# A change to a kernel

A Trainium2 kernel in Tile. Each change is traced through the code before it is run; then its result is given, and at the end why.

## The inputs

The reference program's inputs, by name, type and shape:

~~~text
x: float32 [16, 1024, 256]
adj: int32 [1024, 1024]
L0_gnn_mlp1_w: float32 [256, 512]
L0_gnn_mlp1_b: float32 [512]
L0_gnn_mlp2_w: float32 [512, 256]
L0_gnn_mlp2_b: float32 [256]
L0_gnn_W_fc: float32 [512, 512]
L0_gnn_a_fc: float32 [1024, 1]
L0_gnn_W_hand: float32 [256, 256]
L0_gnn_a_hand: float32 [512, 1]
L1_gnn_W: float32 [256, 256]
L1_gnn_a: float32 [512, 1]
~~~

## The kernel

This version passes the check below. Parts that the changes do not touch are left out, as marked.

~~~python
from contextlib import ExitStack
import concourse.bass as bass
import concourse.tile as tile
from concourse import mybir
from concourse._compat import with_exitstack
from concourse.masks import make_identity
F32 = mybir.dt.float32
BF16 = mybir.dt.bfloat16
I32 = mybir.dt.int32
U8 = mybir.dt.uint8
AF = mybir.ActivationFunctionType
OP = mybir.AluOpType
AX = mybir.AxisListType
PSUM = bass.MemoryType.PSUM
P = 128
HALF = 512
BIG = 1.0e30
EPS = 1e-5
SLOPE_A = 0.2
SLOPE_B = 0.01
from functools import partial
# ... lines 22 to 25 left out
def fast_path(ctx: ExitStack, tc: tile.TileContext, alarm, x, adj, w1, b1, w2, b2, w_fc, a_fc,
              w_hand, a_hand, w_l1, a_l1, out):
    nc = tc.nc
    NB, N, F = x.shape
    H = w1.shape[1]
    NT = N // P
    FC = F // P
    HC = H // P
    NH = N // HALF
    TH = HALF // P
    R = H + 2
    K = H + 1
    const = ctx.enter_context(tc.tile_pool(name="const", bufs=1))
    big = ctx.enter_context(tc.tile_pool(name="big", bufs=1))
    work = ctx.enter_context(tc.tile_pool(name="work", bufs=2))
    small = ctx.enter_context(tc.tile_pool(name="small", bufs=3))
    psum = ctx.enter_context(tc.tile_pool(name="psum", bufs=1, space=PSUM))
    dram = ctx.enter_context(tc.tile_pool(name="dram", bufs=1, space=bass.MemoryType.DRAM))
    def mm_psum(name):
        return psum.tile([P, HALF], F32, tag="mm", name=name, bufs=4)
# ... lines 46 to 49 left out
    def load_x(b, name):
        xt = big.tile([P, NT, F], F32, tag="x", name=f"{name}_{b}", bufs=2)
        nc.sync.dma_start(xt, x[b].rearrange("(t p) f -> p t f", p=P))
        return xt
# ... lines 54 to 64 left out
    nc.gpsimd.affine_select(out=upto, in_=upto, pattern=[[1, P]], compare_op=OP.is_ge, fill=0.0,
                            base=0, channel_multiplier=-1)
    after = const.tile([P, P], F32, name="after")
# ... lines 68 to 70 left out
    b1_sb = const.tile([P, HC], F32, name="b1_sb")
# ... lines 72 to 76 left out
    def attention_weight(src, vec, kc, fo, parts, name):
        per = fo // parts
        extra = 2 // parts
        lo = 0 if parts == 2 else extra
        t = const.tile([P, kc, parts, per + extra], F32, name=name)
        for g in range(parts):
            nc.sync.dma_start(
                t[:, :, g, lo:lo + per],
                src[:, g * per:(g + 1) * per].rearrange("(c p) f -> p c f", p=P))
        a_bc = big.tile([P, 2, fo], F32, tag="seq", name=name + "_a", bufs=2)
        nc.sync.dma_start(a_bc.rearrange("p s f -> p (s f)"), broadcast_rows(vec, 2 * fo))
        for s in range(2):
            col = t[:, :, s, per] if parts == 2 else t[:, :, 0, s]
            for c in range(kc):
                acc = small.tile([P, 2], F32, tag="wacc", name="wacc")
                for g in range(parts):
                    junk = work.tile([P, HALF], F32, tag="e1", name="wjunk")
                    nc.vector.scalar_tensor_tensor(
                        junk[:, :per], t[:, c, g, lo:lo + per], 1.0,
                        a_bc[:, s, g * per:(g + 1) * per], op0=OP.mult, op1=OP.mult,
                        accum_out=acc[:, g:g + 1])
                if parts == 2:
                    nc.vector.tensor_add(col[:, c:c + 1], acc[:, 0:1], acc[:, 1:2])
                else:
                    nc.vector.tensor_copy(col[:, c:c + 1], acc[:, 0:1])
        return t
    wfc_sb = attention_weight(w_fc, a_fc, HC, H, 2, "wfc_sb")
    w2_sb = const.tile([P, HC, F], F32, name="w2_sb")
# ... lines 105 to 111 stand in the diff
    nc.vector.memset(zero, 0.0)
    for k in range(2):
        for s in range(2):
            nc.sync.dma_start(fine_d[k][N:N + 1, s * K:(s + 1) * K], zero)
            nc.sync.dma_start(coarse_d[k][s * P:s * P + 1, s * K:(s + 1) * K], zero)
    edge = const.tile([P, NT, N], U8, name="edge")
    trouble = const.tile([P, 2], F32, name="trouble")
    nc.vector.memset(trouble, 0.0)
    def build_masks(t):
        valid = work.tile([P, N], BF16, tag="e1", name="valid")
        low = small.tile([P, NH + 1], F32, tag="low", name="low")
        for h in range(NH):
            a_t = work.tile([P, HALF], I32, tag="e2", name="adj_t")
            nc.sync.dma_start(a_t, adj[t * P:(t + 1) * P, h * HALF:(h + 1) * HALF])
            nc.vector.tensor_scalar(valid[:, h * HALF:(h + 1) * HALF], a_t, 0.0, None, op0=OP.is_gt)
            nc.vector.tensor_reduce(low[:, h:h + 1], a_t, AX.X, OP.min)
        nc.vector.tensor_reduce(low[:, NH:], valid, AX.X, OP.max)
        nc.vector.tensor_scalar(low[:, NH:], low[:, NH:], 0.5, None, op0=OP.subtract)
        none = small.tile([P, 1], F32, tag="none", name="none")
        nc.vector.tensor_scalar(none, low[:, NH:], 0.0, None, op0=OP.is_lt)
        nc.vector.tensor_scalar(valid, valid, none, None, op0=OP.max)
        bad = small.tile([P, NH + 1], F32, tag="bad", name="bad")
        nc.vector.tensor_scalar(bad, low, 0.0, None, op0=OP.is_lt)
        for h in range(NH + 1):
            nc.vector.tensor_max(trouble[:, 0:1], trouble[:, 0:1], bad[:, h:h + 1])
        pt = psum.tile([P, NT, P], BF16, tag="tr", name="mask_ps", bufs=2)
        for j in range(NT):
# ... lines 139 to 147 stand in the diff
    def row_broadcast(dst, col):
        for u in range(len(col)):
            nc.tensor.transpose(dst[:, u * P:(u + 1) * P], col[u].to_broadcast([P, P]), ident)
    class Norm:
        def __init__(self, get_x, b, which):
            self.get_x, self.name = get_x, f"{which}_{b}"
            self.mv = self.hT = None
        def stats(self, t):
            if self.mv is None:
                self.mv = small.tile([P, NT, nc.vector.BN_AGGR_DIM], F32, tag="mv",
                                     name=f"mv{self.name}")
                self.rstd = small.tile([P, NT], F32, tag="rstd", name=f"rstd{self.name}")
            st = small.tile([P, nc.vector.BN_STATS_DIM], F32, tag="stats", name="stats")
            nc.vector.bn_stats(st, self.get_x()[:, t, :])
            nc.vector.bn_aggr(self.mv[:, t, :], st)
        def root(self, h):
            r = self.rstd[:, h * TH:(h + 1) * TH]
            nc.gpsimd.tensor_scalar_add(r, self.mv[:, h * TH:(h + 1) * TH, 1], EPS)
            nc.gpsimd.tensor_tensor(r, r, power[:, :TH], OP.pow)
        def turn(self, t):
            h, u = divmod(t, TH)
            if self.hT is None:
                self.hT = big.tile([P, FC, N], F32, tag="hT", name=f"hT{self.name}", bufs=2)
# ... lines 171 to 178 left out
            if u == TH - 1:
# ... lines 180 to 182 left out
        def stats_steps(self, h):
            return [partial(self.stats, t) for t in half(h)] + [partial(self.root, h)]
        def turn_steps(self, h):
            return [partial(self.turn, t) for t in half(h)]
    def half(h):
        return range(h * TH, (h + 1) * TH)
    class Masked:
        def __init__(self, get_hT, w_sb, slope, b, which):
            self.get_hT, self.w_sb, self.slope, self.name = get_hT, w_sb, slope, f"{which}_{b}"
            self.hm = None
            self.att = {}
            self.out = {}
        def project(self, t):
            if self.hm is None:
                self.hm = big.tile([P, NT, 2 + F + 1], F32, tag="hm", name=f"hm{self.name}",
                                   bufs=1)
                nc.gpsimd.memset(self.hm[:, :, 2 + F:], 1.0)
            ps = mm_psum(f"p{self.name}_{t}")
# ... lines 201 to 210 left out
        def vectors(self):
            slope = self.slope
            f1, f2 = self.hm[:, :, 0], self.hm[:, :, 1]
            ext_ps = tr_psum(f"extps{self.name}")
            row_broadcast(ext_ps[:, :2 * P], cols(self.ext))
            top = small.tile([P, 4], F32, tag="top", name=f"top{self.name}")
            nc.vector.tensor_reduce(top[:, 0:1], ext_ps[:, :P], AX.X, OP.max)
            nc.vector.tensor_reduce(top[:, 1:2], ext_ps[:, P:2 * P], AX.X, OP.min)
            g = small.tile([P, NT], F32, tag="g", name=f"g{self.name}")
            nc.vector.tensor_scalar(g, f1, top[:, 0:1], 0.0, op0=OP.add, op1=OP.max)
            nc.vector.tensor_scalar(top[:, 2:3], top[:, 0:1], slope - 1.0, None, op0=OP.mult)
            nc.vector.tensor_scalar(top[:, 3:4], top[:, 0:1], -slope, None, op0=OP.mult)
            nc.vector.scalar_tensor_tensor(trouble[:, 1:2], top[:, 0:1], top[:, 1:2],
                                           trouble[:, 1:2], op0=OP.subtract, op1=OP.max)
            self.qwd = qwd = small.tile([P, 3, NT], F32, tag="qwd", name=f"qwd{self.name}")
            nc.scalar.activation(qwd[:, 0, :], g, AF.Exp, scale=slope - 1.0)
            nc.scalar.activation(qwd[:, 1, :], f2, AF.Exp, bias=top[:, 2:3], scale=1.0 - slope)
            nc.scalar.activation(qwd[:, 2, :], f2, AF.Exp, bias=top[:, 3:4], scale=slope)
            nc.vector.tensor_scalar_max(qwd[:, 1, :], qwd[:, 1, :], W_MIN)
            nc.vector.tensor_scalar_max(qwd[:, 2, :], qwd[:, 2, :], D_MIN)
        def row(self):
            rows_ps = bc_psum(f"rowsps{self.name}")
            row_broadcast(rows_ps, cols(self.qwd[:, 0, :]))
            self.rows = work.tile([P, N], F32, tag="rows", name=f"rows{self.name}")
            nc.scalar.copy(self.rows, rows_ps)
# ... lines 236 to 253 stand in the diff
            ps, name = self.out[t], f"{self.name}_{t}"
            rec = small.tile([P, 1], F32, tag="rec1", name=f"rec{name}")
            nc.vector.reciprocal(rec, ps[:, F:F + 1])
            e = self.e = work.tile([P, F], F32, tag="e2", name=f"e{name}")
            nc.vector.tensor_scalar(e, ps[:, :F], rec, 0.0, op0=OP.mult, op1=OP.min)
            pos = work.tile([P, F], F32, tag="e1", name=f"pos{name}")
            nc.scalar.activation(pos, ps[:, :F], AF.Relu, scale=rec)
            nc.scalar.activation(e, e, AF.Exp)
            nc.scalar.activation(e, e, AF.Exp, bias=neg1)
            nc.gpsimd.tensor_add(pos, pos, o_nat[:, t, :])
            nc.gpsimd.tensor_add(e, e, pos)
            self.out[t] = e
        def update(self, t, xt):
            nc.vector.scalar_tensor_tensor(xt[:, t, :], self.out[t], 0.0, xt[:, t, :], op0=OP.max,
                                           op1=OP.add)
    class Gnn1(Masked):
        def finish(self, t, xt, b):
            ps = self.out[t]
            rec = small.tile([P, 1], F32, tag="rec1", name=f"rec{self.name}_{t}")
# ... lines 273 to 279 stand in the diff
    class Dense:
        def __init__(self, b):
# ... lines 282 to 287 stand in the diff
                self.resT = big.tile([P, HC, N], F32, tag="resT", name=f"resT_{self.b}", bufs=2)
            ps = mm_psum(f"m1_{self.b}_{h}_{c}")
            for kc in range(FC):
                nc.tensor.matmul(ps, lhsT=w1_sb[:, kc, c * P:(c + 1) * P],
                                 rhs=hT[:, kc, h * HALF:(h + 1) * HALF],
                                 start=(kc == 0), stop=(kc == FC - 1))
            nc.scalar.activation(self.resT[:, c, h * HALF:(h + 1) * HALF], ps, AF.Relu,
                                 bias=b1_sb[:, c:c + 1])
        def project(self, t, g):
            if self.h_nat is None:
                self.h_nat = big.tile([P, NT, 2, F + 1], F32, tag="seq", name=f"hnat_{self.b}",
                                      bufs=2)
                self.fs = small.tile([P, 2, NT], F32, tag="fs", name=f"fs_{self.b}")
            ps = mm_psum(f"h_{self.b}_{t}_{g}")
            for kc in range(HC):
                nc.tensor.matmul(ps[:, :F + 1], lhsT=self.resT[:, kc, t * P:(t + 1) * P],
                                 rhs=wfc_sb[:, kc, g, :], start=(kc == 0), stop=(kc == HC - 1))
            nc.scalar.copy(self.h_nat[:, t, g, :], ps[:, :F + 1])
            if g == 0:
                nc.gpsimd.tensor_copy(self.fs[:, 0, t:t + 1], self.h_nat[:, t, 0, F:])
                nc.gpsimd.memset(self.h_nat[:, t, 0, F:], 1.0)
        def row(self):
            b = self.b
# ... lines 311 to 315 left out
            self.r2 = work.tile([P, N], F32, tag="rows", name=f"r2_{b}")
            nc.scalar.copy(self.r2, r2_ps)
            ext_ps = tr_psum(f"extdps_{b}")
            row_broadcast(ext_ps[:, :P], [ext])
            self.top = small.tile([P, 3], F32, tag="topd", name=f"topd_{b}")
            nc.vector.tensor_reduce(self.top[:, 0:1], ext_ps[:, :P], AX.X, OP.max)
            nc.vector.tensor_scalar(self.top[:, 1:2], self.top[:, 0:1], -1.0, None, op0=OP.mult)
            nc.vector.tensor_scalar(self.top[:, 2:3], self.top[:, 0:1], -SLOPE_A, None,
                                    op0=OP.mult)
            self.ranks = small.tile([P, 3, NT], F32, tag="rank", name=f"rank_{b}")
            nc.gpsimd.memset(self.ranks[:, 0, :], 0.0)
            self.place = small.tile([P, NT], I32, tag="place", name=f"place_{b}")
        def rank(self, t):
            r2, rank = self.r2, self.ranks
            s = self.fs[:, 1, t:t + 1]
            junk = work.tile([P, N], U8, tag="junk", name=f"junk_{self.b}_{t}", bufs=1)
            if t:
                nc.vector.tensor_scalar(junk[:, :t * P], r2[:, :t * P], s, None, op0=OP.is_le,
                                        op1=OP.add, accum_out=rank[:, 0, t:t + 1])
            nc.vector.tensor_scalar(junk[:, t * P:], r2[:, t * P:], s, None, op0=OP.is_lt,
                                    op1=OP.add, accum_out=rank[:, 1, t:t + 1])
            nc.vector.scalar_tensor_tensor(junk[:, t * P:(t + 1) * P], r2[:, t * P:(t + 1) * P], s,
                                           after, op0=OP.is_equal, op1=OP.mult,
                                           accum_out=rank[:, 2, t:t + 1])
            nc.vector.scalar_tensor_tensor(self.place[:, t:t + 1], rank[:, 0, t:t + 1],
                                           rank[:, 1, t:t + 1], rank[:, 2, t:t + 1], op0=OP.add,
# ... lines 342 to 351 stand in the diff
            nc.vector.tensor_scalar(self.q, f1, self.top[:, 0:1], 0.0, op0=OP.add, op1=OP.max)
            nc.scalar.activation(self.q, self.q, AF.Exp, scale=SLOPE_A - 1.0)
            self.signs = small.tile([P, NT], F32, tag="signs", name=f"signs_{self.b}")
        def sign(self, t):
            junk = work.tile([P, N], mybir.dt.int8, tag="junk2", name=f"junk2_{self.b}_{t}",
                             bufs=1)
            nc.scalar.activation(junk, self.r2, AF.Sign, bias=self.fs[:, 0, t:t + 1],
                                 accum_out=self.signs[:, t:t + 1])
        def count(self):
            self.k = k = small.tile([P, 2, NT], I32, tag="k", name=f"k_{self.b}")
            nc.vector.tensor_scalar(k[:, 0, :], self.signs, -0.5, N / 2, op0=OP.mult, op1=OP.add)
# ... lines 363 to 369 stand in the diff
            nc.scalar.activation(self.bd[:, 0, :], xs[:, :, K], AF.Exp, bias=self.top[:, 1:2],
                                 scale=1.0)
            nc.scalar.activation(self.bd[:, 1, :], xs[:, :, K], AF.Exp, bias=self.top[:, 2:3],
                                 scale=SLOPE_A)
            self.tt = big.tile([P, NT, K], F32, tag="seq", name=f"tt_{b}", bufs=2)
            self.all_t = work.tile([P, K], F32, tag="all", name=f"all_{b}", bufs=1)
            nc.gpsimd.memset(self.tt[:, 0, :], 0.0)
        def sum_before(self, r):
            xs, bd, tt = self.xs, self.bd, self.tt
            if r == 0:
                nc.vector.tensor_scalar(tt[:, 1, :], xs[:, 0, :K], bd[:, 1, 0:1], None, op0=OP.mult)
            else:
                nc.vector.scalar_tensor_tensor(tt[:, r + 1, :] if r + 1 < NT else self.all_t,
                                               xs[:, r, :K], bd[:, 1, r:r + 1], tt[:, r, :],
                                               op0=OP.mult, op1=OP.add)
        def write_before(self):
            nc.sync.dma_start(fine_d[self.b % 2][:N, :K].rearrange("(p r) f -> p r f", p=P),
                              self.tt)
        def sum_behind(self, r):
            xs, bd = self.xs, self.bd
            if r == NT - 1:
                nc.vector.tensor_scalar(xs[:, r, :K], xs[:, r, :K], bd[:, 0, r:r + 1], None,
                                        op0=OP.mult)
            else:
                nc.vector.scalar_tensor_tensor(xs[:, r, :K], xs[:, r, :K], bd[:, 0, r:r + 1],
                                               xs[:, r + 1, :K], op0=OP.mult, op1=OP.add)
        def write_behind(self):
            nc.sync.dma_start(fine_d[self.b % 2][:N, K:].rearrange("(p r) f -> p r f", p=P),
                              self.xs[:, :, :K])
        def carry(self, s):
            lhsT, total = ((upto, self.all_t), (after, self.xs[:, 0, :]))[s]
            carry = work.tile([P, K], F32, tag="carry", name=f"carry_{self.b}_{s}", bufs=2)
            for lo, n in ((0, F + 1), (F + 1, F)):
                ps = mm_psum(f"carry_{self.b}_{s}_{lo}")
                nc.tensor.matmul(ps[:, :n], lhsT=lhsT, rhs=total[:, lo:lo + n], start=True,
                                 stop=True)
                nc.scalar.copy(carry[:, lo:lo + n], ps[:, :n])
            coarse = coarse_d[self.b % 2]
            nc.sync.dma_start(coarse[:P, K:] if s else coarse[1:P + 1, :K], carry)
        def gather(self, h, coarse, u):
            if h not in self.got:
                self.got[h] = big.tile([P, TH, 2 * K], F32, tag="seq", name=f"got_{self.b}_{h}",
                                       bufs=2)
            t = h * TH + u
# ... lines 414 to 418 left out
        def share(self, h):
            got = self.got[h]
            qh = self.q[:, h * TH:(h + 1) * TH]
            self.den = den = small.tile([P, 2, TH], F32, tag="den", name=f"den_{self.b}_{h}")
# ... lines 423 to 426 left out
        def mean(self, h, u):
            got, den, name = self.got[h], self.den, f"{self.b}_{h}_{u}"
            part = work.tile([P, K], F32, tag="part", name=f"part_{name}")
            nc.scalar.activation(part, got[:, u, :K], AF.Copy, scale=den[:, 1, u:u + 1])
            hp = self.hps[u] = work.tile([P, K], F32, tag="hp", name=f"hp_{name}", bufs=TH)
            nc.vector.scalar_tensor_tensor(hp, got[:, u, K:], den[:, 0, u:u + 1], part,
                                           op0=OP.mult, op1=OP.add)
        def merge(self, h, c):
            ps = self.ps = tr_psum(f"hpT_{self.b}_{h}_{c}")
            lo = c * P + (c >= HC // 2)
            for u in range(TH):
                nc.tensor.transpose(ps[:, u * P:(u + 1) * P], self.hps[u][:, lo:lo + P], ident)
# ... lines 439 to 447 left out
        def merge_steps(self, h):
            def step(c):
                if c:
                    last = self.e
                if c < HC:
# ... lines 453 to 455 left out
            return [partial(step, c) for c in range(HC + 1)]
        def mlp2(self, h, c):
            if self.oT is None:
                self.oT = big.tile([P, FC, N], F32, tag="hT", name=f"oT_{self.b}", bufs=2)
            ps = mm_psum(f"m2_{self.b}_{h}_{c}")
            for kc in range(HC):
                nc.tensor.matmul(ps, lhsT=w2_sb[:, kc, c * P:(c + 1) * P],
                                 rhs=self.resT[:, kc, h * HALF:(h + 1) * HALF],
                                 start=(kc == 0), stop=(kc == HC - 1))
            nc.scalar.activation(self.oT[:, c, h * HALF:(h + 1) * HALF], ps, AF.Relu,
                                 bias=b2_sb[:, c:c + 1])
        def natural(self, q):
            if self.o_nat is None:
                self.o_nat = big.tile([P, NT, F], F32, tag="onat", name=f"onat_{self.b}", bufs=1)
# ... lines 470 to 474 left out
                                        self.oT[:, c, t * P:(t + 1) * P], ident)
            nc.scalar.activation(self.o_nat[:, 2 * q:2 * q + 2, :],
                                 ps.rearrange("p (u f) -> p u f", u=2), AF.Identity, bias=neg1)
    PERIOD = 142.0
    xn = {0: x_first}
    xs = {}
    norm1, norm2, dense, gnn0, gnn1 = {}, {}, {}, {}, {}
    def load_first(b):
        xn[b] = load_x(b, "xn")
    def load_again(b):
        xs[b] = load_x(b, "x")
    for b in range(NB):
        dense[b] = Dense(b)
        norm1[b] = Norm(lambda b=b: xn[b], b, 0)
        norm2[b] = Norm(lambda b=b: xs[b], b, 1)
        gnn0[b] = Gnn0(lambda b=b: dense[b].oT, wh_sb, SLOPE_A, b, "a")
        gnn1[b] = Gnn1(lambda b=b: norm2[b].hT, wl_sb, SLOPE_B, b, "b")
    def each(f, *ranges):
        out = [()]
        for r in ranges:
            out = [o + (i,) for o in out for i in r]
        return [partial(f, *o) for o in out]
    def first_norm(t0, b):
# ... lines 498 to 505 stand in the diff
        for lo, hi, first, last in spans:
# ... lines 507 to 534 stand in the diff
            at(t0 + 118 + 10.5 * h, t0 + 125 + 10.5 * h, each(d.mlp2, [h], range(FC)))
            at(t0 + 125 + 10.5 * h, t0 + 128.5 + 10.5 * h, each(gnn0[b].project, half(h)))
        at(t0 + 139.2, t0 + 139.2, [gnn0[b].extremes])
        at(t0 + 139.3, t0 + 139.9, each(d.natural, range(NT // 2)))
    def weigh_first(t0, b):
# ... lines 540 to 585 stand in the diff
        base = b * PERIOD
        weigh_first(base, b)
        masked_first(base, b)
        masked_second(base, b)
        if b + 1 < NB:
            dense_begin(base, b + 1)
            dense_sums(base, b + 1)
# ... lines 593 to 599 stand in the diff
        for _, _, step in sorted(table, key=lambda entry: entry[:2]):
            step()
    nc.vector.tensor_scalar(trouble[:, 1:2], trouble[:, 1:2], SPREAD, None, op0=OP.is_gt)
    nc.vector.tensor_max(trouble[:, 0:1], trouble[:, 0:1], trouble[:, 1:2])
    all_ps = tr_psum("all_ps")
    row_broadcast(all_ps[:, :P], [trouble[:, 0:1]])
    nc.vector.tensor_reduce(trouble[:, 1:2], all_ps[:, :P], AX.X, OP.max)
    nc.vector.tensor_copy(alarm, trouble[0:1, 1:2])
@with_exitstack
def general_path(ctx: ExitStack, tc: tile.TileContext, x, adj, w1, b1, w2, b2, w_fc, a_fc,
                  w_hand, a_hand, w_l1, a_l1, out):
    nc = tc.nc
    NB, N, F = x.shape
    H = w1.shape[1]
    NT = N // P
    FC = F // P
    HC = H // P
    NH = N // HALF
    TH = HALF // P
    const = ctx.enter_context(tc.tile_pool(name="const", bufs=1))
    big = ctx.enter_context(tc.tile_pool(name="big", bufs=1))
    work = ctx.enter_context(tc.tile_pool(name="work", bufs=2))
    small = ctx.enter_context(tc.tile_pool(name="small", bufs=3))
    psum = ctx.enter_context(tc.tile_pool(name="psum", bufs=1, space=PSUM))
    def mm_psum(name):
        return psum.tile([P, HALF], F32, tag="mm", name=name, bufs=4)
# ... lines 626 to 629 left out
    def load_x(b):
        xt = big.tile([P, NT, F], F32, tag="x", name=f"x_{b}", bufs=2)
        nc.sync.dma_start(xt, x[b].rearrange("(t p) f -> p t f", p=P))
        return xt
# ... lines 634 to 646 left out
    b1_sb = const.tile([P, HC], F32, name="b1_sb")
# ... lines 648 to 652 left out
    def attention_weight(src, vec, kc, fo, parts, first, name):
# ... lines 654 to 659 left out
        a_bc = big.tile([P, 2, fo], F32, tag="hnat", name=name + "_a", bufs=1)
# ... lines 661 to 676 left out
    wfc_sb = attention_weight(w_fc, a_fc, HC, H, 2, 1, "wfc_sb")
    w2_sb = const.tile([P, HC, F], F32, name="w2_sb")
# ... lines 679 to 681 left out
    valid = [const.tile([P, NT, N], U8, name=f"valid{k}") for k in range(2)]
    masked = [const.tile([P, NT, N], U8, name=f"masked{k}") for k in range(2)]
    empty = [const.tile([P, NT], F32, name=f"empty{k}") for k in range(2)]
    def build_masks(t):
        for h in range(NH):
            a_t = work.tile([P, HALF], I32, tag="w", name="adj_t")
            nc.sync.dma_start(a_t, adj[t * P:(t + 1) * P, h * HALF:(h + 1) * HALF])
            for k, cmp in enumerate((OP.is_gt, OP.not_equal)):
                nc.vector.tensor_scalar(valid[k][:, t, h * HALF:(h + 1) * HALF], a_t, 0.0, None,
                                        op0=cmp)
        for k in range(2):
# ... lines 693 to 696 left out
            miss = work.tile([P, N], BF16, tag="e1", name="miss")
# ... lines 698 to 703 left out
    def norm_transpose(xt, b, which):
        stats = small.tile([P, NT, nc.vector.BN_STATS_DIM], F32, tag="stats", name="stats")
        mv = small.tile([P, NT, nc.vector.BN_AGGR_DIM], F32, tag="mv", name="mv")
        for t in range(NT):
            nc.vector.bn_stats(stats[:, t, :], xt[:, t, :])
            nc.vector.bn_aggr(mv[:, t, :], stats[:, t, :])
# ... lines 710 to 712 left out
        hT = big.tile([P, FC, N], F32, tag="hT", name=f"hT{which}_{b}", bufs=2)
        for h in range(NH):
            ps = [tr_psum(f"nt{which}_{b}_{h}_{c}") for c in range(FC)]
            for u in range(TH):
                t = h * TH + u
                hn = work.tile([P, F], F32, tag="hn", name=f"hn{which}_{b}_{t}")
                nc.vector.tensor_scalar(hn, xt[:, t, :], mv[:, t, 0:1], rstd[:, t:t + 1],
# ... lines 720 to 728 left out
    def cols(t2d, first=0, n=None):
        n = t2d.shape[1] if n is None else n
        return [t2d[:, first + u:first + u + 1] for u in range(n)]
    def dense_attention(h_nat, b, resT):
# ... lines 733 to 741 left out
        nc.scalar.activation(bd[:, 0, :], f2, AF.Exp, bias=top[:, 1:2], scale=1.0)
        nc.scalar.activation(bd[:, 1, :], f2, AF.Exp, bias=top[:, 2:3], scale=SLOPE_A)
# ... lines 744 to 751 left out
        for h in range(NH):
            rows_ps = bc_psum(f"rows_{b}_{h}")
            row_broadcast(rows_ps[:, 0, :], cols(ac[:, 0, :], h * TH, TH))
            row_broadcast(rows_ps[:, 1, :], cols(ac[:, 1, :], h * TH, TH))
            rows = work.tile([P, 2, HALF], F32, tag="rows", name=f"rowsd_{b}_{h}")
            nc.scalar.copy(rows, rows_ps)
            att = []
            part = work.tile([P, HALF], F32, tag="part", name=f"part_{b}_{h}", bufs=1)
            for j in range(NT):
                w = work.tile([P, HALF], F32, tag="w", name=f"wd_{b}_{h}_{j}")
                nc.scalar.activation(w, rows[:, 1, :], AF.Copy, scale=bd[:, 1, j:j + 1])
                a_t = big.tile([P, HALF], F32, tag="att", name=f"attd_{b}_{h}_{j}", bufs=16)
                nc.vector.scalar_tensor_tensor(a_t, rows[:, 0, :], bd[:, 0, j:j + 1], w,
                                               op0=OP.mult, op1=OP.max)
                if j == 1:
                    nc.vector.tensor_add(part, att[0], a_t)
                elif j > 1:
                    nc.vector.tensor_add(part, part, a_t)
                att.append(a_t)
            accs = {}
            def products(c):
                accs[c] = mm_psum(f"acc_{b}_{h}_{c}")
                lo = 1 + (c % 2) * P
                for j in range(NT):
                    nc.tensor.matmul(accs[c], lhsT=h_nat[:, j, c // 2, lo:lo + P], rhs=att[j],
# ... lines 777 to 779 left out
            for u in range(TH):
                nc.tensor.matmul(sums[:, u:u + 1], lhsT=part[:, u * P:(u + 1) * P], rhs=ones,
                                 start=True, stop=True)
            rec = small.tile([P, TH], F32, tag="rec", name=f"rec_{b}_{h}")
            nc.vector.reciprocal(rec, sums[:, :TH])
# ... lines 785 to 788 left out
            for c in range(HC):
# ... lines 790 to 800 left out
    def project(hT, w_sb, kc, name):
        t_out = big.tile([P, NT, 2 + F + 1], F32, tag="hm", name=name, bufs=1)
        nc.gpsimd.memset(t_out[:, :, 2 + F:], 1.0)
        for t in range(NT):
            ps = mm_psum(f"{name}_{t}")
# ... lines 806 to 810 left out
    def masked_attention(hm, k, slope, name, finish):
# ... lines 812 to 818 left out
        g = work.tile([P, N], F32, tag="g", name=f"g_{name}", bufs=1)
        nc.scalar.activation(g, r2f, AF.Identity, bias=lift[:, 1:2])
        mx = small.tile([P, NT], F32, tag="mx", name=f"mx_{name}")
        for t in range(NT):
            junk = work.tile([P, N], BF16, tag="junk", name=f"junk_{name}_{t}", bufs=1)
# ... lines 824 to 835 left out
        for h in range(NH):
            rows_ps = bc_psum(f"rowsps_{name}_{h}")
            row_broadcast(rows_ps[:, 0, :], cols(uv[:, 0, :], h * TH, TH))
            row_broadcast(rows_ps[:, 1, :], cols(uv[:, 1, :], h * TH, TH))
            rows = work.tile([P, 2, HALF], F32, tag="rows", name=f"rows_{name}_{h}")
            nc.scalar.copy(rows, rows_ps)
            att = []
            for j in range(NT):
                w = work.tile([P, HALF], F32, tag="w", name=f"w_{name}_{h}_{j}")
                nc.scalar.activation(w, rows[:, 1, :], AF.Identity, bias=sf2[:, j:j + 1])
                a_t = big.tile([P, HALF], F32, tag="att", name=f"att_{name}_{h}_{j}", bufs=16)
                nc.vector.scalar_tensor_tensor(a_t, rows[:, 0, :], hm[:, j, 1:2], w, op0=OP.add,
                                               op1=OP.max)
                nc.vector.scalar_tensor_tensor(a_t, masked[k][:, j, h * HALF:(h + 1) * HALF], -BIG,
                                               a_t, op0=OP.mult, op1=OP.min)
                nc.scalar.activation(a_t, a_t, AF.Exp)
                att.append(a_t)
            for u in range(TH):
                ps = mm_psum(f"o_{name}_{h}_{u}")
                for j in range(NT):
                    nc.tensor.matmul(ps[:, :F + 1], lhsT=att[j][:, u * P:(u + 1) * P],
                                     rhs=hm[:, j, 2:], start=(j == 0), stop=(j == NT - 1))
                finish(h * TH + u, ps)
    def mlp1(hT, b):
        resT = big.tile([P, HC, N], F32, tag="resT", name=f"resT_{b}", bufs=1)
        for h in range(NH):
            for c in range(HC):
                ps = mm_psum(f"m1_{b}_{h}_{c}")
# ... lines 864 to 870 left out
    def fc_tile(b):
        return big.tile([P, NT, 2, F + 1], F32, tag="hnat", name=f"hnat_{b}", bufs=1)
    def project_fc(resT, h_nat, b, tiles):
        for t in tiles:
            for g in range(2):
                ps = mm_psum(f"h_{b}_{t}_{g}")
                for kc in range(HC):
                    nc.tensor.matmul(ps[:, :F + 1], lhsT=resT[:, kc, t * P:(t + 1) * P],
                                     rhs=wfc_sb[:, kc, g, :], start=(kc == 0), stop=(kc == HC - 1))
                nc.scalar.copy(h_nat[:, t, g, :], ps[:, :F + 1])
    def mlp2(resT, b):
        oT = big.tile([P, FC, N], F32, tag="hT", name=f"oT_{b}", bufs=2)
        for h in range(NH):
            for c in range(FC):
                ps = mm_psum(f"m2_{b}_{h}_{c}")
                for kc in range(HC):
                    nc.tensor.matmul(ps, lhsT=w2_sb[:, kc, c * P:(c + 1) * P],
                                     rhs=resT[:, kc, h * HALF:(h + 1) * HALF],
                                     start=(kc == 0), stop=(kc == HC - 1))
                nc.scalar.activation(oT[:, c, h * HALF:(h + 1) * HALF], ps, AF.Relu,
                                     bias=b2_sb[:, c:c + 1])
        hm = project(oT, wh_sb, FC, f"hm0_{b}")
        o_nat = big.tile([P, NT, F], F32, tag="onat", name=f"onat_{b}", bufs=1)
        for q in range(NT // 2):
# ... lines 895 to 900 left out
            nc.scalar.activation(o_nat[:, 2 * q:2 * q + 2, :],
                                 ps.rearrange("p (u f) -> p u f", u=2), AF.Identity, bias=neg1)
        return hm, o_nat
    def finish_gnn0(xt, o_nat, b):
        def finish(t, ps):
            rec = small.tile([P, 1], F32, tag="rec1", name=f"rec0_{b}_{t}")
            nc.vector.reciprocal(rec, ps[:, F:F + 1])
            e = work.tile([P, F], F32, tag="e2", name=f"e0_{b}_{t}")
            nc.vector.tensor_scalar(e, ps[:, :F], rec, 0.0, op0=OP.mult, op1=OP.min)
            pos = work.tile([P, F], F32, tag="e1", name=f"pos_{b}_{t}")
            nc.scalar.activation(pos, ps[:, :F], AF.Relu, scale=rec)
            nc.scalar.activation(e, e, AF.Exp)
            nc.scalar.activation(e, e, AF.Exp, bias=neg1)
            nc.gpsimd.tensor_add(pos, pos, o_nat[:, t, :])
            nc.gpsimd.tensor_add(e, e, pos)
            nc.vector.scalar_tensor_tensor(xt[:, t, :], e, 0.0, xt[:, t, :], op0=OP.max, op1=OP.add)
        return finish
    def finish_gnn1(xt, b):
        def finish(t, ps):
            rec = small.tile([P, 1], F32, tag="rec1", name=f"rec1_{b}_{t}")
            nc.vector.reciprocal(rec, ps[:, F:F + 1])
            r = work.tile([P, F], F32, tag="e1", name=f"r_{b}_{t}")
            nc.scalar.activation(r, ps[:, :F], AF.Relu, scale=rec)
            nc.gpsimd.tensor_add(xt[:, t, :], xt[:, t, :], r)
            if t % TH == TH - 1:
                t0 = t - TH + 1
                nc.sync.dma_start(out[b, t0 * P:(t + 1) * P, :].rearrange("(t p) f -> p t f", p=P),
                                  xt[:, t0:t + 1, :])
        return finish
# ... lines 930 to 932 left out
    for b in range(NB):
        xt, more = x_next, b + 1 < NB
# ... lines 935 to 940 left out
        hm, o_nat = mlp2(resT, b)
        if more:
            resT = mlp1(norm_transpose(x_next, b + 1, 0), b + 1)
        masked_attention(hm, 0, SLOPE_A, f"a_{b}", finish_gnn0(xt, o_nat, b))
# ... lines 945 to 947 left out
        hm = project(norm_transpose(xt, b, 1), wl_sb, FC, f"hm1_{b}")
        if more:
            project_fc(resT, h_nat, b + 1, range(NT // 2, NT))
        masked_attention(hm, 1, SLOPE_B, f"b_{b}", finish_gnn1(xt, b))
def two_layer_gat(tc, *args):
    nc = tc.nc
    with tc.tile_pool(name="alarm", bufs=1) as pool:
        alarm = pool.tile([1, 1], I32, name="alarm")
        fast_path(tc, alarm, *args)
        with tc.If(nc.values_load(alarm[0:1, 0:1], min_val=0, max_val=1,
                                  skip_runtime_bounds_check_because="it is 0 or 1") > 0):
# ... lines 959 to 961 left out
def kernel(**inputs):
# ... lines 963 to 967 left out
    for name in _INS:
        a = _np.ascontiguousarray(inputs[name])
        arrays[f"in_{name}_dram"] = a
        args.append(nc.dram_tensor(f"in_{name}_dram", a.shape, mybir.dt.from_np(a.dtype),
                                   kind="ExternalInput").ap())
    args.append(nc.dram_tensor("out_0_dram", inputs['x'].shape, F32, kind="ExternalOutput").ap())
# ... lines 974 to 977 left out
~~~

## The check

Each version is built for the chip and then run in the instruction-level simulator with its race detector on. The run must end, and the outputs must be finite and agree with the reference within bounds. A version can fail by a data race, a semaphore race, a deadlock, NaN or inf, wrong values, a read of memory that it has not written, or a refusal by the build. The simulator fills memory that was never written with NaN and refuses most reads of bytes that still belong to an earlier tile. Tile gives a tile its slot at its first write; tiles of one tag take their slots in the order in which the code first writes them, while other ready work may be reordered; a deadlock over slots is found when the kernel is built.

## Change 1, to the kernel above

~~~diff
--- before.py
+++ after.py
@@ -105,7 +105,7 @@
     nc.sync.dma_start(w2_sb, w2.rearrange("(c p) o -> p c o", p=P))
     wh_sb = attention_weight(w_hand, a_hand, FC, F, 1, "wh_sb")
     wl_sb = attention_weight(w_l1, a_l1, FC, F, 1, "wl_sb")
-    sorted_d = [dram.tile([N, R], F32, name=f"sorted{k}") for k in range(2)]
+    sorted_d = [nc.dram_tensor(f"sorted{k}", [N, R], F32, kind="Internal").ap() for k in range(2)]
     fine_d = [dram.tile([N + 1, 2 * K], F32, name=f"fine{k}") for k in range(2)]
     coarse_d = [dram.tile([P + 1, 2 * K], F32, name=f"coarse{k}") for k in range(2)]
     zero = work.tile([1, K], F32, tag="carry", name="zero", bufs=2)
@@ -139,9 +139,16 @@
             nc.tensor.transpose(pt[:, j, :], valid[:, j * P:(j + 1) * P], ident16)
         nc.vector.tensor_copy(edge[:, :, t * P:(t + 1) * P], pt)
     table = []
+    PAIR = 2 * P
+    NQ = N // PAIR
+    ATT = 16
     def at(lo, hi, steps):
         for i, step in enumerate(steps):
             table.append((lo + (hi - lo) * i / len(steps), len(table), step))
+    def wait_for(later, earlier, reason):
+        tc.add_manual_dep(later.ins, earlier.ins.name,
+                          mybir.DependencyInfo(mybir.DependencyClass.Sync,
+                                               mybir.DependencyReason.DATA), reason=reason)
     def cols(t2d, first=0, n=None):
         n = t2d.shape[1] if n is None else n
         return [t2d[:, first + u:first + u + 1] for u in range(n)]
@@ -236,18 +243,19 @@
         def scale(self, j):
             nc.scalar.activation(self.hm[:, j, 2:], self.hm[:, j, 2:], AF.Copy,
                                  scale=self.qwd[:, 2, j:j + 1])
-        def weight(self, h, j):
-            a_t = big.tile([P, HALF], F32, tag="att", name=f"att{self.name}_{h}_{j}", bufs=12)
-            nc.vector.scalar_tensor_tensor(a_t, self.rows[:, h * HALF:(h + 1) * HALF],
+        def weight(self, q, j):
+            a_t = big.tile([P, PAIR], F32, tag="att", name=f"att{self.name}_{q}_{j}", bufs=ATT)
+            nc.vector.scalar_tensor_tensor(a_t, self.rows[:, q * PAIR:(q + 1) * PAIR],
                                            self.qwd[:, 1, j:j + 1],
-                                           edge[:, j, h * HALF:(h + 1) * HALF], op0=OP.max,
+                                           edge[:, j, q * PAIR:(q + 1) * PAIR], op0=OP.max,
                                            op1=OP.mult)
-            self.att[h, j] = a_t
-        def product(self, t):
-            h, u = divmod(t, TH)
-            ps = self.out[t] = mm_psum(f"o{self.name}_{t}")
-            for j in range(NT):
-                nc.tensor.matmul(ps[:, :F + 1], lhsT=self.att[h, j][:, u * P:(u + 1) * P],
+            self.att[q, j] = a_t
+        def product(self, q, j):
+            for t in (2 * q, 2 * q + 1):
+                if j == 0:
+                    self.out[t] = mm_psum(f"o{self.name}_{t}")
+                nc.tensor.matmul(self.out[t][:, :F + 1],
+                                 lhsT=self.att[q, j][:, (t % 2) * P:(t % 2 + 1) * P],
                                  rhs=self.hm[:, j, 2:], start=(j == 0), stop=(j == NT - 1))
     class Gnn0(Masked):
         def finish(self, t, o_nat):
@@ -273,7 +281,7 @@
             nc.vector.reciprocal(rec, ps[:, F:F + 1])
             r = work.tile([P, F], F32, tag="e1", name=f"r{self.name}_{t}")
             nc.scalar.activation(r, ps[:, :F], AF.Relu, scale=rec)
-            nc.gpsimd.tensor_add(xt[:, t, :], xt[:, t, :], r)
+            nc.vector.tensor_add(xt[:, t, :], xt[:, t, :], r)
         def store(self, h, xt, b):
             nc.sync.dma_start(out[b, h * HALF:(h + 1) * HALF, :].rearrange("(t p) f -> p t f", p=P),
                               xt[:, h * TH:(h + 1) * TH, :])
@@ -282,6 +290,7 @@
             self.b = b
             self.resT = self.h_nat = self.oT = self.o_nat = None
             self.hps = {}
+            self.writers = []
             self.got = {}
         def mlp1(self, h, c, hT):
             if self.resT is None:
@@ -342,10 +351,12 @@
                                            op1=OP.add)
         def scatter(self, t):
             made = nc.gpsimd.indirect_dma_start(
-                out=sorted_d[self.b % 2][:, :],
+                out=sorted_d[self.b % 2],
                 out_offset=bass.IndirectOffsetOnAxis(ap=self.place[:, t:t + 1], axis=0),
                 in_=self.h_nat[:, t].rearrange("p g f -> p (g f)"), in_offset=None)
-            tc.declare_no_dep(made.ins, group=f"scatter{self.b}", reason="distinct rows")
+            if self.b >= 2:
+                wait_for(made, dense[self.b - 2].reader, "the buffer is read")
+            self.writers.append(made)
         def query(self):
             f1 = self.fs[:, 0, :]
             self.q = small.tile([P, NT], F32, tag="qd", name=f"qd_{self.b}")
@@ -363,7 +374,10 @@
             nc.vector.tensor_scalar(k[:, 1, :], k[:, 0, :], 3, None, op0=OP.arith_shift_right)
         def read_sorted(self):
             self.xs = big.tile([P, NT, R], F32, tag="seq", name=f"xs_{self.b}", bufs=2)
-            nc.sync.dma_start(self.xs, sorted_d[self.b % 2].rearrange("(p r) f -> p r f", p=P))
+            self.reader = nc.sync.dma_start(
+                self.xs, sorted_d[self.b % 2].rearrange("(p r) f -> p r f", p=P))
+            for made in self.writers:
+                wait_for(self.reader, made, "rows of the buffer")
         def sums_begin(self):
             b, xs = self.b, self.xs
             self.bd = small.tile([P, 2, NT], F32, tag="bd", name=f"bd_{b}")
@@ -498,8 +512,8 @@
         n = norm1[b]
         at(t0 - 22, t0 - 18, n.stats_steps(0))
         at(t0 - 18, t0 - 14, n.stats_steps(1))
-        at(t0 - 2, t0 + 1, n.turn_steps(0))
-        at(t0 + 1, t0 + 4, n.turn_steps(1))
+        at(t0 + 6, t0 + 9, n.turn_steps(0))
+        at(t0 + 11, t0 + 14, n.turn_steps(1))
     def first_mlp(spans, b):
         d = dense[b]
         steps = [lambda h=h, c=c: d.mlp1(h, c, norm1[b].hT) for h in range(NH) for c in range(HC)]
@@ -507,28 +521,28 @@
             at(lo, hi, steps[first:last])
     def dense_begin(t0, b):
         d = dense[b]
-        at(t0 + 4, t0 + 18, [partial(d.project, t, 1) for t in range(NT)])
+        at(t0 + 0, t0 + 18, [partial(d.project, t, 1) for t in range(NT)])
         at(t0 + 18, t0 + 34, [partial(d.project, t, 0) for t in range(NT)])
-        at(t0 + 21, t0 + 22, [d.row])
+        at(t0 + 20, t0 + 20, [d.row])
         at(t0 + 22.5, t0 + 37.5, each(d.rank, range(NT)))
         at(t0 + 24.4, t0 + 39.4, each(d.scatter, range(NT)))
         at(t0 + 40, t0 + 40, [d.query])
-        at(t0 + 41, t0 + 41, [d.read_sorted])
+        at(t0 + 39, t0 + 39, [d.read_sorted])
     def dense_sums(t0, b):
         d = dense[b]
-        at(t0 + 51, t0 + 51, [d.sums_begin])
-        at(t0 + 52, t0 + 60, each(d.sum_before, range(NT)))
-        at(t0 + 60, t0 + 60, [d.write_before])
-        at(t0 + 60, t0 + 69, each(d.sum_behind, range(NT - 1, -1, -1)))
-        at(t0 + 69, t0 + 69, [d.write_behind])
-        at(t0 + 64, t0 + 81, each(d.sign, range(NT)))
-        at(t0 + 71.5, t0 + 72.5, each(d.carry, range(2)))
-        at(t0 + 81, t0 + 81, [d.count])
+        at(t0 + 49, t0 + 49, [d.sums_begin])
+        at(t0 + 49.5, t0 + 57, each(d.sum_before, range(NT)))
+        at(t0 + 57, t0 + 57, [d.write_before])
+        at(t0 + 57, t0 + 65, each(d.sum_behind, range(NT - 1, -1, -1)))
+        at(t0 + 65, t0 + 65, [d.write_behind])
+        at(t0 + 62, t0 + 78, each(d.sign, range(NT)))
+        at(t0 + 67, t0 + 67, each(d.carry, range(2)))
+        at(t0 + 78.5, t0 + 78.5, [d.count])
     def dense_end(t0, b):
         d = dense[b]
         for h in range(NH):
-            at(t0 + 88 + 11 * h, t0 + 92 + 11 * h, each(d.gather, [h], [0], range(TH)))
-            at(t0 + 92 + 11 * h, t0 + 99 + 11 * h, each(d.gather, [h], [1], range(TH)))
+            at(t0 + 84 + 4 * h, t0 + 88 + 4 * h, each(d.gather, [h], [0], range(TH)))
+            at(t0 + 92 + 7 * h, t0 + 99 + 7 * h, each(d.gather, [h], [1], range(TH)))
             at(t0 + 104 + 9 * h, t0 + 104 + 9 * h, [partial(d.share, h)])
             at(t0 + 104 + 9 * h, t0 + 107 + 9 * h, each(d.mean, [h], range(TH)))
             at(t0 + 107 + 9 * h, t0 + 116 + 9 * h, d.merge_steps(h))
@@ -540,46 +554,56 @@
         m = gnn0[b]
         at(t0 + 0.9, t0 + 0.9, [m.vectors])
         at(t0 + 5, t0 + 5, [m.row])
-        at(t0 + 6, t0 + 12, each(m.scale, range(NT)))
-        at(t0 + 6, t0 + 13, each(m.weight, [0], range(NT)))
-        at(t0 + 13, t0 + 17, each(m.weight, [1], range(TH)))
+        at(t0 + 6, t0 + 18, each(m.scale, range(NT)))
+        at(t0 + 9, t0 + 11, each(m.weight, [0], range(NT)))
+        at(t0 + 14, t0 + 18, each(m.weight, [1], range(NT)))
     def masked_first(t0, b):
         m = gnn0[b]
         at(t0 + 8, t0 + 8, [partial(load_again, b)])
-        at(t0 + 34, t0 + 62, each(m.product, range(NT)))
-        at(t0 + 47.6, t0 + 48, each(m.weight, [1], range(TH, NT)))
-        at(t0 + 37.5, t0 + 65.5, [lambda t=t: m.finish(t, dense[b].o_nat) for t in range(NT)])
-        at(t0 + 42.5, t0 + 70.5, [lambda t=t: m.update(t, xs[b]) for t in range(NT)])
+        at(t0 + 34, t0 + 62, each(m.product, range(NQ), range(NT)))
+        at(t0 + 38, t0 + 45, each(m.weight, [2], range(NT)))
+        at(t0 + 45, t0 + 52, each(m.weight, [3], range(NT)))
+        for q in range(NQ):
+            for t in (2 * q, 2 * q + 1):
+                lo = t0 + 41.1 + 7 * q + (t % 2)
+                at(lo, lo, [lambda t=t: m.finish(t, dense[b].o_nat)])
+                at(lo + 4, lo + 4, [lambda t=t: m.update(t, xs[b])])
         n = norm2[b]
+        for t in range(NT):
+            lo = t0 + 45.5 + 7 * (t // 2) + t % 2
+            at(lo, lo, [partial(n.stats, t)])
         for h in range(NH):
-            at(t0 + 43.5 + 14 * h, t0 + 57.5 + 14 * h, each(n.stats, half(h)))
-            at(t0 + 55 + 14 * h, t0 + 55 + 14 * h, [partial(n.root, h)])
-        at(t0 + 57, t0 + 60, n.turn_steps(0))
-        at(t0 + 70.5, t0 + 73, n.turn_steps(1))
+            at(t0 + 54 + 14 * h, t0 + 54 + 14 * h, [partial(n.root, h)])
+        at(t0 + 62, t0 + 62, n.turn_steps(0))
+        at(t0 + 69, t0 + 70, n.turn_steps(1))
     def masked_second(t0, b):
         m = gnn1[b]
-        at(t0 + 62, t0 + 66, each(m.project, half(0)))
+        at(t0 + 64, t0 + 68, each(m.project, half(0)))
         at(t0 + 73, t0 + 77, each(m.project, half(1)))
         at(t0 + 77.2, t0 + 77.2, [m.extremes])
         at(t0 + 80, t0 + 80, [m.vectors])
         at(t0 + 84, t0 + 84, [m.row])
         at(t0 + 84.1, t0 + 87.4, each(m.scale, range(NT)))
-        at(t0 + 84.2, t0 + 87.5, each(m.weight, [0], range(NT)))
-        at(t0 + 88.5, t0 + 92, each(m.weight, [1], range(TH)))
-        at(t0 + 88, t0 + 116, each(m.product, range(NT)))
-        at(t0 + 101.6, t0 + 102, each(m.weight, [1], range(TH, NT)))
-        at(t0 + 91.5, t0 + 119.5, [lambda t=t: m.finish(t, xs[b], b) for t in range(NT)])
+        at(t0 + 84.2, t0 + 87.8, each(m.weight, [0], range(NT)))
+        at(t0 + 88.5, t0 + 92, each(m.weight, [1], range(NT)))
+        at(t0 + 88, t0 + 116, each(m.product, range(NQ), range(NT)))
+        at(t0 + 92, t0 + 96, each(m.weight, [2], range(NT)))
+        at(t0 + 99, t0 + 102, each(m.weight, [3], range(NT)))
+        for q in range(NQ):
+            for t in (2 * q, 2 * q + 1):
+                lo = t0 + 95.1 + 7 * q + t % 2
+                at(lo, lo, [lambda t=t: m.finish(t, xs[b], b)])
         for h in range(NH):
-            at(t0 + 105 + 14 * h, t0 + 105 + 14 * h, [lambda h=h: m.store(h, xs[b], b)])
+            at(t0 + 104 + 14 * h, t0 + 104 + 14 * h, [lambda h=h: m.store(h, xs[b], b)])
     base = -1 * PERIOD
-    first_norm(base, 0)
-    first_mlp([(base + 4, base + 4, 0, 2 * HC)], 0)
-    dense_begin(base + 5, 0)
+    first_norm(base - 15, 0)
+    first_mlp([(base, base, 0, 2 * HC)], 0)
+    dense_begin(base, 0)
     at(base + 5, base + 5, [partial(load_first, 1)])
     first_norm(base + 60, 1)
-    first_mlp([(base + 66, base + 80, 0, 2 * HC)], 1)
+    first_mlp([(base + 75, base + 82, 0, 2 * HC)], 1)
     at(base + 51.5, base + 87.5, each(build_masks, range(NT)))
-    dense_sums(base + 5, 0)
+    dense_sums(base, 0)
     dense_end(base, 0)
     at(base + 70, base + 70, [partial(load_first, 2)])
     for b in range(NB):
@@ -593,7 +617,7 @@
             dense_end(base, b + 1)
         if b + 2 < NB:
             first_norm(base, b + 2)
-            first_mlp([(base + 66, base + 71, 0, 3), (base + 77, base + 87, 3, 2 * HC)], b + 2)
+            first_mlp([(base + 63, base + 63, 0, 1), (base + 68, base + 73, 1, 4), (base + 77, base + 87, 4, 2 * HC)], b + 2)
         if b + 3 < NB:
             at(base + 20, base + 20, [partial(load_first, b + 3)])
     with tc.manual_schedule():
~~~

### Trace

1. Hunks in order.
   - `sorted_d` becomes two raw `nc.dram_tensor(... kind="Internal").ap()` tensors instead of DRAM pool tiles.
   - New names `PAIR`, `NQ`, `ATT`, `wait_for`.
   - `weight`/`product` work on 256-column pairs. Tag `att` goes to 16 slots of [128,256], and two `mm` banks are open per pair.
   - `Gnn1.finish` moves its add from GpSimd to VectorE.
   - `Dense` gains `writers`. `scatter` drops `declare_no_dep` and adds a manual edge, and `read_sorted` keeps `reader` with edges to the writers.
   - Times change in `first_norm`, `dense_begin`, `dense_sums`, `dense_end`, `weigh_first`, `masked_first`, `masked_second`, the prologue and `first_mlp`.

2. Sizes. The right shift by 3 in `count` fits NT = 8, so N = 1024, NH = 2, TH = 4, PAIR = 256, NQ = 4. `wfc_sb` having `F + 1` columns per half gives H = 2F. With F = 256: HC = 4, FC = 2, K = 513, R = 514. The `att` tag shrinks from 12 × 2048 = 24576 to 16 × 1024 = 16384 bytes per partition, and nothing else grows on chip.

3. Are the `att` slots enough in program order? In `gnn0`, pairs 0 and 1 (times 9 to 18) fill all 16. `product(0,j)` is at 34 + 0.875j and `weight(2,j)` at 38 + 0.875j, so each reuse follows the matmuls that free it. `product(1,j)` is at 41 + 0.875j and `weight(3,j)` at 45 + 0.875j. In `gnn1`, `weight(2,j)` is at 92 + 0.5j against `product(0,j)` at 88 + 0.875j; for j = 7 that is 95.5 after 94.125. `weight(3,7)` is at 101.625 and `product(1,7)` at 101.125; for j = 0 they are 99 and 95. Every weight also precedes its product: `weight(2,·)` starts at 38 with its product at 48, and `weight(3,·)` ends before 102 with its product at 109. No slot cycle.

4. Do two open accumulations disturb each other? `self.out[t] = mm_psum(...)` gives each t its own [128,512] fp32 tile, which is one 2 KiB bank. The Trainium skill says a first matmul clears the has-written bits only of the bank it writes, over the quadrants written. Separate banks therefore let even and odd t interleave, with `start=(j == 0)` on each.

5. Does tag `mm` with 4 slots run out? Pair q opens two tiles at 34 + 7q, and its finishes stand at 41.1 + 7q and 42.1 + 7q, while pair q+1 opens at 41 + 7q. All four slots are then held between 41 and 41.1, and three until 42.1. Other `mm` users in a period: dense projections up to 32, `mlp1` at 63, 68 to 73 and 77 to 87, carry at 67, second projections 64 to 68 and 73 to 77, `mlp2` and the `gnn0` projections from 118. None falls in 41–42.1, 48–49.1 or 55–56.1. At 63 only tile 7 is still held, so `mlp1` gets a bank. The `gnn1` windows 95–96.1, 102–103.1 and 109–110.1 contain none either. The last product of a pair, at 40.125 + 7q, precedes its finish.

6. Finish chain. `e` lives under tag `e2` with 2 slots from finish to `update`, 4 units later: t = 0 at 41.1 to 45.1, t = 1 at 42.1 to 46.1, next finish at 48.1. Two suffice. Statistics at 45.5 + 7(t//2) + t%2 follow each update. `root(0)` at 54 follows the t = 3 statistics at 53.5, and `root(1)` at 68 follows 67.5. Turns at 62 and 69 follow `root(0)` and `root(1)` respectively. `store(0)` at 104 follows the t = 3 finish at 103.1, and `store(1)` at 118 follows 117.1.

7. `hm` has one slot: the last `gnn0` product is near 61.1 and the second projection allocates at 64; its last product is near 115.1 and the next `gnn0` projection is at 125. `rows` has two: `gnn0` rows 5 to 52, `r2` 20 to 78, `gnn1` rows at 84. Both fit.

8. `x` and `hT`, two slots each. Norm 1 of b+2 now reads `xn` until 13.25. `load_again(b)` at 8 takes the slot whose earlier tile was stored at 118 of the previous period, and `load_first(b+3)` at 20 comes after 13.25. In the prologue, `load_first(2)` at base+70 takes the slot of x 0, turned before base; x 1 is turned until about base+73.25 in the other. For `hT`: `oT(b)` ends before time 0, norm 1 runs 6 to 87, norm 2 62 to 77, `oT(b+1)` from 118. Never three live.

9. Is `hT` ready for moved `mlp1` calls? For b = 0, `first_norm(base - 15, 0)` turns end before base−1 and `first_mlp` stands at base. Equal-time `dense_begin` entries come later in `table`, and the sort key includes `len(table)`. For b = 1, turns end by base+73.25 and `mlp1` starts at base+75. Turns may hold `tr` tiles (lines left out), but masks at base+65, 69.5 and 74 fall outside 66–68.25 and 71–73.25.

10. `seq`, two slots. `h_nat` is live from 0 to the last scatter at 37.525, `xs` from 39, `tt` from 49. `tt` ends with the write at 57 and `xs` with carry at 67. `got[0]` at 84 and the earlier `got[1]` at 88 take these. The next `h_nat` at 142 follows the last mean before 116. Gathers at 84 follow `count` at 78.5 and the writes at 57 and 65; the coarse ones at 92 follow carry at 67; `share(1)` at 113 follows coarse gathers ending before 106.

11. Sorted buffer. Does the read wait for all rows? The last scatter is traced at 37.525 and `read_sorted` at 39, so `self.writers` has all eight when the loop adds `wait_for(self.reader, made, ...)`. Overwrite by batch b waits on `dense[b - 2].reader`, already set one period or more earlier. Write against older write follows through that reader, which waited on the old writers. The helper passes the later instruction first, with class `Sync`; this matches an edge drawn from the dependent to the one waited for.

12. Without `declare_no_dep`, are the eight scatters of one batch a conflict? Each moves 2 × 257 = 514 floats into rows `place`, a rank made of the `is_le`, `is_lt` and tie counts. Ranks are distinct by construction, so the bytes are disjoint. If raw DRAM accesses were tracked, extra ordering would only slow them. How the detector treats dynamic rows of a raw tensor is not shown, and the Trainium skill does not say. Every row is written before the read.

13. `nc.vector.tensor_add` on SBUF fp32 operands is legal, and both operands start in partition 0. `dense` in `scatter` is a closure name bound before any step runs.

14. Weighing. Slots, banks and order close by numbers. The riskiest access is the `sorted_d` read, closed by `wait_for(self.reader, made, "rows of the buffer")` and, for reuse, `wait_for(made, dense[self.b - 2].reader, ...)`. A residual risk is a DRAM race over the undeclared scatters. The forecast is a pass.

Verdict before the run: it passes the check (chance of passing: 77 in 100).

### Result

The version passed the check.

## Why change 1 passed

A near version read memory that it had not written, or went out of bounds:

~~~text
RuntimeError: Attempt to read data for sbuf tensor hT0_1_704 (id: 145) accessed memory that's uninitialized
~~~

From that version to this one:

~~~diff
--- before.py
+++ after.py
@@ -602,5 +602,5 @@
     at(base + 5, base + 5, [partial(load_first, 1)])
     first_norm(base + 60, 1)
-    first_mlp([(base + 66, base + 80, 0, 2 * HC)], 1)
+    first_mlp([(base + 75, base + 82, 0, 2 * HC)], 1)
     at(base + 51.5, base + 87.5, each(build_masks, range(NT)))
     dense_sums(base, 0)
~~~

Two schedules must agree: `n.turn_steps` fills `hT`, and `mlp1` reads `rhs=hT[:, kc, h * HALF:(h + 1) * HALF]`. Steps run in the order of `sorted(table, key=lambda entry: entry[:2])`, so the times, with ties broken by table order, decide whether a read is written after its writers.

The change moves the turns to `at(t0 + 6, t0 + 9, ...)` and `at(t0 + 11, t0 + 14, ...)`. With `first_norm(base + 60, 1)` they fall at base+66, 66.75, 67.5, 68.25 and base+71, 71.75, 72.5, 73.25.

The near version kept `(base + 66, base + 80, 0, 2 * HC)`. At base+66 `turn(0)` comes first by table order and creates the tile. `mlp1(0, 0)` then reads columns 0 to 511 before turns 1 to 3 have run. The message names `hT0_1`, which is `norm1[1]`'s tile. With HC = 4, `mlp1(1, 0)` at base+73 also preceded the turn at base+73.25.

The deciding rule comes from code and message: a read written before the first writer of its bytes has no producer to wait for and meets bytes that its tile has not written, here bytes never written at all. `first_mlp([(base + 75, base + 82, 0, 2 * HC)], 1)` starts after the last turn. In the earlier passing kernel the turns ended at base+63.25, ahead of base+66.

On a chip. No chip run of this version is shown, and a pass in the simulator leaves that open.

The trace in hindsight. The forecast was right. Step 9 decided it: "turns end by base+73.25 and `mlp1` starts at base+75" is exactly what the near version broke.

Step 8 is false in part. Step 8 says `load_again(b)` "takes the slot whose earlier tile was stored at 118 of the previous period". For b = 0 the earlier tile is `xn` of batch 1, never stored, last read by the turn at base+73.25; the order still holds.

F = 256 in step 2 is the last dimension of `x` in the printed inputs. Step 11's edge direction and step 12's doubt about scatters without `declare_no_dep` were unproved; the pass shows only that the simulator's race detector reported nothing there. Step 9 rests on `tr` code, and step 5 on a list of `mm` users, that are partly left out.

To carry over. When a retimed schedule moves the steps that fill a tile, recompute the last writer's time and the first reader's time for every call, the prologue's separate call included, and check ties by table order.
